# A change to a kernel

A Trainium2 kernel in raw Bass. Each change is traced through the code before it is run; then its result is given, and at the end why.

## The kernel

This version passes the check below.

~~~python
from contextlib import ExitStack
import numpy as np
import concourse.bass as bass
from concourse import mybir
BATCH, FEATS, DIM = 2048, 26, 128
HID1, HID2 = 512, 256
ONEHOT = [4, 6, 7, 9, 10, 15, 17, 19, 22, 0]
VECS = FEATS + 1
PAIRS = VECS * (VECS - 1) // 2
KT = 3
KP = PAIRS // KT
TILES = 16
P = 128
def build(nc, dense_t, ids, ids_t, tables, weights, y):
    fp32, fp32r, fp16, i32 = (mybir.dt.float32, mybir.dt.float32r, mybir.dt.float16, mybir.dt.int32)
    ALU, ACT = mybir.AluOpType, mybir.ActivationFunctionType
    TD = 2
    DUOS = TILES // TD
    DS = TD * P
    RP = 125
    GATHERED = [f for f in reversed(range(FEATS)) if f not in ONEHOT]
    NH, NG = len(ONEHOT), len(GATHERED)
    CH = [tables[f].shape[0] // RP for f in ONEHOT]
    CH_AT = [sum(CH[:n]) for n in range(NH)]
    CH_MAX = max(CH)
    assert all(tables[f].shape[0] == RP * c for f, c in zip(ONEHOT, CH)) and NG % 2 == 0
    PACKS = 2 * NH
    PW = CH_MAX // 2
    RING = 6
    RAWS, HIGHS = 3, 2
    PARTS = 2
    FG = 2
    GROUPS = NG // FG
    ROWS_RING = 6
    M1, M2 = HID1 // P, HID2 // P
    GC = VECS - 1
    HALF = 16
    BL = 32
    PAD = BL - GC
    HALVES = 2 * TD
    VEC_USES = GROUPS + HALVES
    W1 = TD
    W2 = W1 + M1
    W3 = W2 + M2
    NW = W3 + 1
    ROWS_AFTER = {}
    for j in range(GROUPS):
        ROWS_AFTER.setdefault((2 * j + 1) * (PACKS - 1) // (2 * GROUPS), []).append(j)
    TURN_AFTER = {RING - 1: 0, RING + 3: 1}
    PAIRS_AFTER = {6: 0, 11: 1}
    LAYER1_AFTER = {13: 0, 14: 1, 15: 2, 16: 3}
    LAYER2_AFTER = {18: 0, 19: 1}
    def place(v):
        return VECS - 1 - v
    def pairs_of(c, n):
        end = PAD + PAIRS - c * (c + 1) // 2
        return slice(end - 1, end - 1 - n if end > n else None, -1)
    ids_v = ids.rearrange("(p t) f -> p t f", t=TILES)
    ctx = ExitStack()
    with ctx:
        def sb(name, shape, dt=fp32):
            return ctx.enter_context(nc.sbuf_tensor(name, shape, dt))
        def bank(name):
            return ctx.enter_context(nc.psum_tensor(name, [P, 512], fp32))
        def sem(name):
            return ctx.enter_context(nc.semaphore(name))
        ids_all = sb("ids_all", [P, TILES, FEATS], i32)
        rows = sb("rows", [P, ROWS_RING, FG, TD, DIM])
        xT = sb("xT", [P, 2, DS])
        vecT = sb("vecT", [P, DS, VECS])
        parts = sb("parts", [RP, PARTS, sum(CH), DIM], fp32r)
        onehot = sb("onehot", [RP, RING, PW, DS], fp32r)
        lines = sb("lines", [33, BATCH])
        ids_i = lines[0:NH, 0:BATCH // 2].bitcast(i32)
        idsT = lines[0:NH, BATCH // 2:BATCH].bitcast(fp16)
        y_row = lines[32:33, :]
        pick = sb("pick", [NH, NH, P], fp16)
        row_f = sb("row_f", [RP, CH_MAX])
        row_8 = sb("row_8", [RP, CH_MAX])
        row_i = sb("row_i", [RP, 2 * CH_MAX], i32)
        ident = sb("ident", [P, P])
        late_len = max(2 * (PAD + PAIRS) + KT * DS + 3 * BL * GC + (M1 + M2) * DS, (RAWS + HIGHS) * CH_MAX * DIM)
        late = sb("late", [P, late_len])
        tables_at = [late[0:RP, n * CH_MAX * DIM:(n + 1) * CH_MAX * DIM] for n in range(RAWS + HIGHS)]
        raw, high = tables_at[:RAWS], tables_at[RAWS:]
        at = 0
        def late_view(n):
            nonlocal at
            at += n
            return late[:, at - n:at]
        pairs = late_view(2 * (PAD + PAIRS)).rearrange("p (t m) -> p t m", t=2)
        pairsT = late_view(KT * DS).rearrange("p (k s) -> p k s", k=KT)
        dots = late_view(2 * BL * GC).rearrange("p (t i c) -> p t i c", t=2, c=GC)
        turned = late_view(GC * BL).rearrange("p (c i) -> p c i", c=GC)
        h1 = late_view(M1 * DS).rearrange("p (m s) -> p m s", m=M1)
        h2 = late_view(M2 * DS).rearrange("p (m s) -> p m s", m=M2)
        w_all = sb("w_all", [P, weights.shape[1]])
        w1x = w_all[:, 0:HID1]
        w1x2 = w_all[:, HID1:2 * HID1]
        w1p = w_all[0:KP, 2 * HID1:(2 + KT) * HID1].rearrange("p (k n) -> p k n", k=KT)
        w2_at = (2 + KT) * HID1
        w2_sb = w_all[:, w2_at:w2_at + M1 * HID2].rearrange("p (k n) -> p k n", k=M1)
        small = w2_at + M1 * HID2
        w3_sb = w_all[:, small:small + M2]
        b1_sb = w_all[:, small + M2:small + M2 + M1]
        b2_sb = w_all[:, small + M2 + M1:small + 2 * M2 + M1]
        vec_bank = [bank(f"vec_bank{n}") for n in range(2)]
        work_bank = [bank(f"work_bank{n}") for n in range(2)]
        sum_bank = [bank(f"sum_bank{n}") for n in range(2)]
        id_bank = [bank(f"id_bank{n}") for n in range(2)]
        ids_loaded = sem("ids_loaded")
        ids_t_loaded = sem("ids_t_loaded")
        raw_loaded = [sem(f"raw_loaded{n}") for n in range(RAWS)]
        x_loaded = [sem(f"x_loaded{n}") for n in range(2)]
        weights_loaded = sem("weights_loaded")
        gathered = [sem(f"gathered{n}") for n in range(ROWS_RING)]
        ones_set, ident_set, pick_set = sem("ones_set"), sem("ident_set"), sem("pick_set")
        rows_numbered, row_f_set = sem("rows_numbered"), sem("row_f_set")
        ids_cast = sem("ids_cast")
        masked, high_set, low_set = sem("masked"), sem("high_set"), sem("low_set")
        w1x_summed = sem("w1x_summed")
        tr_filled, tr_drained = sem("tr_filled"), sem("tr_drained")
        gram_filled, gram_drained = sem("gram_filled"), sem("gram_drained")
        work_filled, work_drained = sem("work_filled"), sem("work_drained")
        sum_drained = sem("sum_drained")
        id_filled = sem("id_filled")
        x_copied = sem("x_copied")
        tile_turned, pairs_set = sem("tile_turned"), sem("pairs_set")
        pack_set, pack_done = sem("pack_set"), sem("pack_done")
        y_stored = sem("y_stored")
        block = ctx.enter_context(nc.Block())
        @block.sync
        def _(sp):
            sp.dma_start(ids_all[:], ids_v).then_inc(ids_loaded, 16)
            def load_ids_t(half):
                if half:
                    sp.wait_ge(ids_cast, half)
                cols = slice(half * BATCH // 2, (half + 1) * BATCH // 2)
                sp.dma_start(ids_i, ids_t[:, cols]).then_inc(ids_t_loaded, 16)
            def load_raw(n):
                if n >= RAWS:
                    sp.wait_ge(low_set, n - RAWS + 1)
                src = tables[ONEHOT[n]].rearrange("(p c) d -> p (c d)", c=CH[n])
                dst = raw[n % RAWS][:, 0:CH[n] * DIM]
                sp.dma_start(dst[0:120, :], src[0:120, :]).then_inc(raw_loaded[n % RAWS], 16)
                sp.dma_start(dst[120:RP, :], src[120:RP, :]).then_inc(raw_loaded[n % RAWS], 16)
            def load_x(d):
                if d >= 2:
                    sp.wait_ge(work_filled, NW * (d - 2) + W2)
                sp.dma_start(xT[:, d % 2, :], dense_t[:, d * DS:(d + 1) * DS]).then_inc(x_loaded[d % 2], 16)
            load_ids_t(0)
            for n in range(RAWS):
                load_raw(n)
            load_x(0)
            load_ids_t(1)
            for n in range(RAWS, NH):
                load_raw(n)
            sp.dma_start(w_all[:], weights).then_inc(weights_loaded, 16)
            for d in range(1, DUOS):
                load_x(d)
            sp.wait_ge(work_drained, NW * DUOS)
            sp.dma_start(y.rearrange("b o -> o b"), y_row).then_inc(y_stored, 16)
            sp.wait_ge(y_stored, 16)
        @block.gpsimd
        def _(pool):
            nc.gpsimd.memset(ident[:], 0.0).then_inc(ones_set, 1)
            nc.gpsimd.memset(pick[:], 0.0).then_inc(ones_set, 1)
            nc.gpsimd.iota(row_i[:, 0:CH_MAX], pattern=[[1, CH_MAX]], base=0, channel_multiplier=CH_MAX)
            nc.gpsimd.iota(row_i[:, CH_MAX:2 * CH_MAX], pattern=[[1, CH_MAX]], base=0, channel_multiplier=8
                           ).then_inc(rows_numbered, 1)
            pool.wait_ge(ones_set, 2)
            nc.gpsimd.affine_select(out=ident[:], in_=ident[:], compare_op=ALU.not_equal, fill=1.0, base=0,
                                    pattern=[[-1, P]], channel_multiplier=1).then_inc(ident_set, 1)
            nc.gpsimd.affine_select(out=pick[:], in_=pick[:], compare_op=ALU.not_equal, fill=1.0, base=0,
                                    pattern=[[-1, NH], [0, P]], channel_multiplier=1).then_inc(pick_set, 1)
            pool.wait_ge(ids_loaded, 16)
            for g in range(DUOS * GROUPS):
                d, j = g // GROUPS, g % GROUPS
                if g >= ROWS_RING:
                    pool.wait_ge(tr_filled, g - ROWS_RING + 1)
                for n in range(FG):
                    f = GATHERED[FG * j + n]
                    for t in range(TD):
                        nc.gpsimd.indirect_dma_start(
                            rows[:, g % ROWS_RING, n, t, :], None, tables[f],
                            bass.IndirectOffsetOnAxis(ids_all[:, TD * d + t, f:f + 1], 0)
                        ).then_inc(gathered[g % ROWS_RING], 16)
        @block.vector
        def _(dve):
            dve.wait_ge(rows_numbered, 1)
            nc.vector.tensor_copy(row_f[:], row_i[:, 0:CH_MAX]).then_inc(row_f_set, 1)
            nc.vector.tensor_copy(row_8[:], row_i[:, CH_MAX:2 * CH_MAX]).then_inc(row_f_set, 1)
            def cast_ids(half):
                dve.wait_ge(ids_t_loaded, 16 * (half + 1))
                nc.vector.tensor_copy(idsT[:, half * BATCH // 2:(half + 1) * BATCH // 2], ids_i).then_inc(ids_cast, 1)
            def split_table(n):
                size = CH[n] * DIM
                whole, top = raw[n % RAWS][:, 0:size], high[n % HIGHS][:, 0:size]
                dve.wait_ge(raw_loaded[n % RAWS], 32 * (n // RAWS + 1))
                if n >= HIGHS:
                    dve.wait_ge(high_set, n - HIGHS + 1)
                    dve.wait_ge(low_set, n - HIGHS + 1)
                nc.vector.tensor_scalar(top.bitcast(i32), whole.bitcast(i32), -4096, None, ALU.bitwise_and
                                        ).then_inc(masked, 1)
                dve.wait_ge(masked, n + 1)
                low = parts[:, 1, CH_AT[n]:CH_AT[n] + CH[n], :].rearrange("p c d -> p (c d)")
                nc.vector.tensor_tensor(low, whole, top, ALU.subtract).then_inc(low_set, 1)
            def set_pack(d, p):
                n, c0, w = p // 2, (p % 2) * (CH[p // 2] // 2), CH[p // 2] // 2
                use = PACKS * d + p
                if p % 2 == 0:
                    dve.wait_ge(id_filled, NH * d + n + 1)
                if use >= RING:
                    dve.wait_ge(pack_done, use - RING + 1)
                numbers = (row_8 if CH[n] == 8 else row_f)[:, c0:c0 + w]
                got = id_bank[(NH * d + n) % 2][0:RP, 0:DS]
                nc.vector.tensor_tensor(
                    onehot[:, use % RING, 0:w, :],
                    bass.AP(got.tensor, got.offset, [got.ap[0], [0, w], [1, DS]]),
                    bass.AP(numbers.tensor, numbers.offset, [numbers.ap[0], [1, w], [0, DS]]),
                    ALU.is_equal).then_inc(pack_set, 1)
            def turn(tile):
                dve.wait_ge(gram_drained, 2 * tile + 2)
                if tile:
                    dve.wait_ge(pairs_set, tile)
                nc.vector.transpose(turned.rearrange("p c i -> p (c i)"),
                                    dots[:, tile % 2, :, :].rearrange("p i c -> p c i")).then_inc(tile_turned, 1)
                if tile >= 2:
                    dve.wait_ge(work_filled, NW * ((tile - 2) // TD) + (tile - 2) % TD + 1)
                dve.wait_ge(tile_turned, tile + 1)
                for c in range(GC):
                    last = nc.vector.tensor_copy(pairs[:, tile % 2, pairs_of(c, c + 1)], turned[:, c, 0:c + 1])
                last.then_inc(pairs_set, 1)
            cast_ids(0)
            dve.wait_ge(row_f_set, 2)
            for n in range(NH):
                split_table(n)
                for p in range(2 * n, 2 * n + 2):
                    set_pack(0, p)
                if n == 0:
                    cast_ids(1)
            dve.wait_ge(weights_loaded, 16)
            nc.vector.tensor_tensor(w1x, w1x, w1x2, ALU.add).then_inc(w1x_summed, 1)
            for d in range(1, DUOS):
                for p in range(PACKS):
                    set_pack(d, p)
                    if p in TURN_AFTER:
                        turn(TD * (d - 1) + TURN_AFTER[p])
            for t in range(TD):
                turn(TD * (DUOS - 1) + t)
        @block.scalar
        def _(act):
            def set_high(n):
                act.wait_ge(masked, n + 1)
                nc.scalar.copy(parts[:, 0, CH_AT[n]:CH_AT[n] + CH[n], :].rearrange("p c d -> p (c d)"),
                               high[n % HIGHS][:, 0:CH[n] * DIM]).then_inc(high_set, 1)
            def copy_x(d):
                act.wait_ge(x_loaded[d % 2], 16 * (d // 2 + 1))
                if d:
                    act.wait_ge(gram_filled, 2 * TD * d)
                nc.scalar.copy(vecT[:, :, place(0)], xT[:, d % 2, :]).then_inc(x_copied, 1)
            def drain_sum(d, n):
                use = NH * d + n
                act.wait_ge(pack_done, 2 * use + 2)
                nc.scalar.copy(vecT[:, :, place(ONEHOT[n] + 1)], sum_bank[use % 2][:, 0:DS]).then_inc(sum_drained, 1)
            def drain_rows(d, j):
                use = GROUPS * d + j
                low, high_place = (place(GATHERED[FG * j + n] + 1) for n in range(FG))
                act.wait_ge(tr_filled, use + 1)
                nc.scalar.copy(vecT[:, :, low:high_place + 1:high_place - low].rearrange("d s v -> d v s"),
                               vec_bank[(VEC_USES * d + j) % 2][:].rearrange("d (v s) -> d v s", v=FG)
                               ).then_inc(tr_drained, 1)
            def drain_gram(d, t, h):
                tile, use = TD * d + t, VEC_USES * d + GROUPS + 2 * t + h
                if h == 0 and tile >= 2:
                    act.wait_ge(tile_turned, tile - 1)
                act.wait_ge(gram_filled, 2 * tile + h + 1)
                nc.scalar.copy(dots[:, tile % 2, h * HALF:(h + 1) * HALF, :],
                               vec_bank[use % 2][:, 0:HALF * GC].rearrange("p (i f) -> p i f", f=GC)
                               ).then_inc(gram_drained, 1)
            def drain_pairs(d, t):
                use = NW * d + t
                act.wait_ge(work_filled, use + 1)
                nc.scalar.copy(pairsT[0:KP, :, t * P:(t + 1) * P],
                               work_bank[use % 2][0:KP, 0:KT * P].rearrange("m (b s) -> m b s", b=KT)
                               ).then_inc(work_drained, 1)
            def drain_unit(d, at, m, h, b):
                if d == 0 and at == W1 and m == 0:
                    act.wait_ge(weights_loaded, 16)
                use = NW * d + at + m
                act.wait_ge(work_filled, use + 1)
                nc.scalar.activation(h[:, m, :], work_bank[use % 2][:, 0:DS], ACT.Relu,
                                     bias=b[:, m:m + 1]).then_inc(work_drained, 1)
            def drain_y(d):
                use = NW * d + W3
                act.wait_ge(work_filled, use + 1)
                nc.scalar.copy(y_row.rearrange("o (p t) -> o t p", t=TILES)[:, TD * d:TD * (d + 1), :],
                               work_bank[use % 2][0:1, 0:DS].rearrange("o (t p) -> o t p", t=TD)
                               ).then_inc(work_drained, 1)
            def drain_mlp(d, p):
                if p in PAIRS_AFTER:
                    drain_pairs(d, PAIRS_AFTER[p])
                if p in LAYER1_AFTER:
                    drain_unit(d, W1, LAYER1_AFTER[p], h1, b1_sb)
                if p in LAYER2_AFTER:
                    drain_unit(d, W2, LAYER2_AFTER[p], h2, b2_sb)
            for n in range(HIGHS):
                set_high(n)
            for d in range(DUOS):
                if d:
                    copy_x(d)
                for p in range(PACKS):
                    if d == 0 and p % 2 == 0 and p // 2 + HIGHS < NH:
                        set_high(p // 2 + HIGHS)
                    if p % 2:
                        drain_sum(d, p // 2)
                    for j in ROWS_AFTER.get(p, []):
                        drain_rows(d, j)
                    if d:
                        drain_mlp(d - 1, p)
                    elif p == 1:
                        copy_x(0)
                for t in range(TD):
                    for h in range(2):
                        drain_gram(d, t, h)
                    if d and t == 0:
                        drain_y(d - 1)
            for p in range(PACKS):
                drain_mlp(DUOS - 1, p)
            drain_y(DUOS - 1)
        @block.tensor
        def _(pe):
            def spread_ids(use):
                d, n = use // NH, use % NH
                if d >= DUOS:
                    return
                if use >= 2:
                    pe.wait_ge(pack_set, 2 * (use - 1))
                nc.tensor.matmul(id_bank[use % 2][:, 0:DS], pick[:, n, :],
                                 idsT[:, d * DS:(d + 1) * DS], start=True, stop=True).then_inc(id_filled, 1)
            def lookup(d, p):
                n, c0, w = p // 2, (p % 2) * (CH[p // 2] // 2), CH[p // 2] // 2
                use, into = PACKS * d + p, NH * d + n
                if d == 0 and p % 2 == 0:
                    pe.wait_ge(high_set, n + 1)
                    pe.wait_ge(low_set, n + 1)
                if p % 2 == 0 and into >= 2:
                    pe.wait_ge(sum_drained, into - 1)
                pe.wait_ge(pack_set, use + 1)
                for c in range(w):
                    for part in range(PARTS):
                        last = nc.tensor.matmul(sum_bank[into % 2][:, 0:DS],
                                                parts[:, part, CH_AT[n] + c0 + c, :], onehot[:, use % RING, c, :],
                                                start=(p % 2 == 0 and c == 0 and part == 0),
                                                stop=(p % 2 == 1 and c == w - 1 and part == PARTS - 1))
                last.then_inc(pack_done, 1)
            def free_vec(use):
                d, j = (use - 2) // VEC_USES, (use - 2) % VEC_USES
                if use >= 2 and j < GROUPS:
                    pe.wait_ge(tr_drained, GROUPS * d + j + 1)
                elif use >= 2:
                    pe.wait_ge(gram_drained, HALVES * d + j - GROUPS + 1)
            def transpose_rows(d, j):
                use, into = GROUPS * d + j, VEC_USES * d + j
                pe.wait_ge(gathered[use % ROWS_RING], 16 * FG * TD * (use // ROWS_RING + 1))
                free_vec(into)
                for n in range(FG):
                    for t in range(TD):
                        last = nc.tensor.transpose(vec_bank[into % 2][:, (n * TD + t) * P:(n * TD + t + 1) * P],
                                                   rows[:, use % ROWS_RING, n, t, :], ident[:])
                last.then_inc(tr_filled, 1)
            def gram(d, t, h):
                into = VEC_USES * d + GROUPS + 2 * t + h
                free_vec(into)
                for i in range(HALF):
                    for j in range(4):
                        s = t * P + BL * j + h * HALF + i
                        last = nc.tensor.matmul(vec_bank[into % 2][BL * j:BL * j + GC, i * GC:(i + 1) * GC],
                                                vecT[:, s, 0:GC], vecT[:, s, 1:VECS], start=True, stop=True)
                last.then_inc(gram_filled, 1)
            def free_work(use):
                if use >= 2:
                    pe.wait_ge(work_drained, use - 1)
            def transpose_pairs(d, t):
                use = NW * d + t
                pe.wait_ge(pairs_set, TD * d + t + 1)
                free_work(use)
                for b in range(KT):
                    last = nc.tensor.transpose(work_bank[use % 2][0:KP, b * P:(b + 1) * P],
                                               pairs[:, t, PAD + b * KP:PAD + (b + 1) * KP], ident[:])
                last.then_inc(work_filled, 1)
            def layer1(d, m):
                use = NW * d + W1 + m
                free_work(use)
                cols, out = slice(m * P, (m + 1) * P), work_bank[use % 2][:, 0:DS]
                nc.tensor.matmul(out, w1x[:, cols], xT[:, d % 2, :], start=True, stop=False)
                if m == 0:
                    pe.wait_ge(work_drained, NW * d + W1)
                for b in range(KT):
                    last = nc.tensor.matmul(out, w1p[:, b, cols], pairsT[0:KP, b, :],
                                            start=False, stop=(b == KT - 1))
                last.then_inc(work_filled, 1)
            def layer2(d, m):
                use = NW * d + W2 + m
                free_work(use)
                if m == 0:
                    pe.wait_ge(work_drained, NW * d + W2)
                for b in range(M1):
                    last = nc.tensor.matmul(work_bank[use % 2][:, 0:DS], w2_sb[:, b, m * P:(m + 1) * P],
                                            h1[:, b, :], start=(b == 0), stop=(b == M1 - 1))
                last.then_inc(work_filled, 1)
            def layer3(d):
                use = NW * d + W3
                pe.wait_ge(work_drained, use)
                for b in range(M2):
                    last = nc.tensor.matmul(work_bank[use % 2][0:1, 0:DS], w3_sb[:, b:b + 1], h2[:, b, :],
                                            start=(b == 0), stop=(b == M2 - 1))
                last.then_inc(work_filled, 1)
            def mlp(d, p):
                if p in PAIRS_AFTER:
                    transpose_pairs(d, PAIRS_AFTER[p])
                if p in LAYER1_AFTER:
                    layer1(d, LAYER1_AFTER[p])
                if p in LAYER2_AFTER:
                    layer2(d, LAYER2_AFTER[p])
            pe.wait_ge(pick_set, 1)
            pe.wait_ge(ids_cast, 1)
            spread_ids(0)
            spread_ids(1)
            pe.wait_ge(ident_set, 1)
            for d in range(DUOS):
                if d == 1:
                    pe.wait_ge(w1x_summed, 1)
                for p in range(PACKS):
                    if p % 2:
                        if NH * d + p // 2 + 2 == 4 * NH:
                            pe.wait_ge(ids_cast, 2)
                        spread_ids(NH * d + p // 2 + 2)
                    lookup(d, p)
                    for j in ROWS_AFTER.get(p, []):
                        transpose_rows(d, j)
                    if d:
                        mlp(d - 1, p)
                pe.wait_ge(sum_drained, NH * (d + 1))
                pe.wait_ge(tr_drained, GROUPS * (d + 1))
                pe.wait_ge(x_copied, d + 1)
                for t in range(TD):
                    for h in range(2):
                        gram(d, t, h)
                    if d and t == 0:
                        layer3(d - 1)
            for p in range(PACKS):
                mlp(DUOS - 1, p)
            layer3(DUOS - 1)
def kernel(**inputs):
    import concourse.bacc as bacc
    from concourse.bass_utils import run_bass_kernel_spmd
    nc = bacc.Bacc("TRN2", target_bir_lowering=False, num_devices=1)
    arrays, aps = {}, {}
    def add(name, a):
        a = np.ascontiguousarray(a)
        arrays[f"in_{name}"] = a
        aps[name] = nc.dram_tensor(f"in_{name}", a.shape, mybir.dt.from_np(a.dtype), kind="ExternalInput").ap()
    dense, ids = np.asarray(inputs["r_dense_features"]), np.asarray(inputs["ids"])
    add("dense_t", dense.reshape(P, TILES, DIM).transpose(2, 1, 0).reshape(DIM, BATCH))
    add("ids", ids)
    add("ids_t", ids.reshape(P, TILES, FEATS)[:, :, ONEHOT].transpose(2, 1, 0).reshape(len(ONEHOT), BATCH))
    for f in range(FEATS):
        add(f"tbl_{f}", inputs[f"tbl_{f}"])
    w1, w2, w3 = (np.asarray(inputs[f"W_top{n}"]) for n in (1, 2, 3))
    w1p = np.zeros((P, KT, HID1), w1.dtype)
    w1p[:KP] = w1[P:P + PAIRS].reshape(KT, KP, HID1).transpose(1, 0, 2)
    add("weights", np.concatenate([
        w1[0:P], w1[P + PAIRS:P + PAIRS + P], w1p.reshape(P, KT * HID1),
        w2.reshape(HID1 // P, P, HID2).transpose(1, 0, 2).reshape(P, HID1 // P * HID2),
        w3.reshape(HID2 // P, P).T, np.asarray(inputs["b_top1"]).reshape(HID1 // P, P).T,
        np.asarray(inputs["b_top2"]).reshape(HID2 // P, P).T], axis=1))
    y = nc.dram_tensor("out_y", (BATCH, 1), mybir.dt.float32, kind="ExternalOutput").ap()
    build(nc, aps["dense_t"], aps["ids"], aps["ids_t"], [aps[f"tbl_{f}"] for f in range(FEATS)], aps["weights"], y)
    return run_bass_kernel_spmd(nc, [arrays], core_ids=[0]).results[0]["out_y"]
~~~

## The check

Each version is built for the chip and then run in the instruction-level simulator with its race detector on. The run must end, and the outputs must be finite and agree with the reference within bounds. A version can fail by a data race, a semaphore race, a deadlock, NaN or inf, wrong values, a read of memory that it has not written, or a refusal by the build. The simulator fills memory that was never written with NaN and refuses most reads of bytes that still belong to an earlier tile. The race detector takes semaphore waits and drains, with what follows from them, as order. Queue order serves between TensorE's matmuls and transposes, except in the row-tile case below; on another engine it does not order a compute instruction's write after an earlier compute instruction's read, whatever the distance. It also counts as data races, when nothing orders them, two engines on one PSUM bank and 32-partition quadrant, reads included; two matmuls from different row tiles of one tiling mode into one bank and quadrant; and two Pool instructions in which different Q7 cores both read or both write the same 16 partitions, the cores being counted from each operand's start partition. A wait on an engine's compute instruction covers its earlier compute instructions. Most reads of SBUF or PSUM bytes last written under another tensor's name are refused, padding included.

## Change 1, to the kernel above

~~~diff
--- before.py
+++ after.py
@@ -4,7 +4,7 @@
 from concourse import mybir
 BATCH, FEATS, DIM = 2048, 26, 128
 HID1, HID2 = 512, 256
-ONEHOT = [4, 6, 7, 9, 10, 15, 17, 19, 22, 0]
+ONEHOT = [4, 6, 7, 9, 10, 15, 17, 19]
 VECS = FEATS + 1
 PAIRS = VECS * (VECS - 1) // 2
 KT = 3
@@ -38,18 +38,25 @@
     BL = 32
     PAD = BL - GC
     HALVES = 2 * TD
-    VEC_USES = GROUPS + HALVES
-    W1 = TD
-    W2 = W1 + M1
-    W3 = W2 + M2
-    NW = W3 + 1
+    XS = 4
     ROWS_AFTER = {}
     for j in range(GROUPS):
         ROWS_AFTER.setdefault((2 * j + 1) * (PACKS - 1) // (2 * GROUPS), []).append(j)
-    TURN_AFTER = {RING - 1: 0, RING + 3: 1}
-    PAIRS_AFTER = {6: 0, 11: 1}
-    LAYER1_AFTER = {13: 0, 14: 1, 15: 2, 16: 3}
-    LAYER2_AFTER = {18: 0, 19: 1}
+    TURN_AFTER = {RING - 1: (2, 1), RING + 7: (1, 0)}
+    PAIRS_AFTER = {3: (2, 1), 13: (1, 0)}
+    LAYER1_AFTER = {4: [(0, 0), (0, 1), (0, 2)], 5: [(0, 3), (1, 0), (1, 1)], 6: [(1, 2), (1, 3), (2, 0)],
+                    7: [(2, 1), (2, 2), (2, 3)], 8: [(3, 0), (3, 1)], 9: [(3, 2), (3, 3)]}
+    LAYER2_AFTER = {10: [(0, 0), (0, 1), (0, 2)], 11: [(0, 3), (1, 0), (1, 1)], 12: [(1, 2), (1, 3)]}
+    LAYER3_AFTER = 15
+    NW = TD + M1 + M2 + 1
+    def pairs_at(d, t):
+        return NW * d + 1 if t else max(NW * d - 1, 0)
+    def layer1_at(d, m):
+        return NW * d + 2 + m
+    def layer2_at(d, m):
+        return NW * d + 2 + M1 + m
+    def layer3_at(d):
+        return NW * (d + 1) - (d == DUOS - 1)
     def place(v):
         return VECS - 1 - v
     def pairs_of(c, n):
@@ -66,14 +73,13 @@
             return ctx.enter_context(nc.semaphore(name))
         ids_all = sb("ids_all", [P, TILES, FEATS], i32)
         rows = sb("rows", [P, ROWS_RING, FG, TD, DIM])
-        xT = sb("xT", [P, 2, DS])
-        vecT = sb("vecT", [P, DS, VECS])
+        xT = sb("xT", [P, XS, DS])
+        vecT = sb("vecT", [P, 2, DS, VECS])
         parts = sb("parts", [RP, PARTS, sum(CH), DIM], fp32r)
         onehot = sb("onehot", [RP, RING, PW, DS], fp32r)
-        lines = sb("lines", [33, BATCH])
-        ids_i = lines[0:NH, 0:BATCH // 2].bitcast(i32)
-        idsT = lines[0:NH, BATCH // 2:BATCH].bitcast(fp16)
-        y_row = lines[32:33, :]
+        lines = sb("lines", [65, BATCH], fp16)
+        idsT = lines[0:NH, :]
+        y_half = [lines[32 * (h + 1):32 * (h + 1) + 1, :].bitcast(fp32) for h in range(2)]
         pick = sb("pick", [NH, NH, P], fp16)
         row_f = sb("row_f", [RP, CH_MAX])
         row_8 = sb("row_8", [RP, CH_MAX])
@@ -95,6 +101,7 @@
         h1 = late_view(M1 * DS).rearrange("p (m s) -> p m s", m=M1)
         h2 = late_view(M2 * DS).rearrange("p (m s) -> p m s", m=M2)
         w_all = sb("w_all", [P, weights.shape[1]])
+        ids_i = w_all[0:NH, 0:BATCH].bitcast(i32)
         w1x = w_all[:, 0:HID1]
         w1x2 = w_all[:, HID1:2 * HID1]
         w1p = w_all[0:KP, 2 * HID1:(2 + KT) * HID1].rearrange("p (k n) -> p k n", k=KT)
@@ -104,14 +111,14 @@
         w3_sb = w_all[:, small:small + M2]
         b1_sb = w_all[:, small + M2:small + M2 + M1]
         b2_sb = w_all[:, small + M2 + M1:small + 2 * M2 + M1]
-        vec_bank = [bank(f"vec_bank{n}") for n in range(2)]
+        vec_bank, gram_bank = bank("vec_bank"), bank("gram_bank")
         work_bank = [bank(f"work_bank{n}") for n in range(2)]
         sum_bank = [bank(f"sum_bank{n}") for n in range(2)]
         id_bank = [bank(f"id_bank{n}") for n in range(2)]
         ids_loaded = sem("ids_loaded")
         ids_t_loaded = sem("ids_t_loaded")
         raw_loaded = [sem(f"raw_loaded{n}") for n in range(RAWS)]
-        x_loaded = [sem(f"x_loaded{n}") for n in range(2)]
+        x_loaded = [sem(f"x_loaded{n}") for n in range(XS)]
         weights_loaded = sem("weights_loaded")
         gathered = [sem(f"gathered{n}") for n in range(ROWS_RING)]
         ones_set, ident_set, pick_set = sem("ones_set"), sem("ident_set"), sem("pick_set")
@@ -132,11 +139,7 @@
         @block.sync
         def _(sp):
             sp.dma_start(ids_all[:], ids_v).then_inc(ids_loaded, 16)
-            def load_ids_t(half):
-                if half:
-                    sp.wait_ge(ids_cast, half)
-                cols = slice(half * BATCH // 2, (half + 1) * BATCH // 2)
-                sp.dma_start(ids_i, ids_t[:, cols]).then_inc(ids_t_loaded, 16)
+            sp.dma_start(ids_i, ids_t).then_inc(ids_t_loaded, 16)
             def load_raw(n):
                 if n >= RAWS:
                     sp.wait_ge(low_set, n - RAWS + 1)
@@ -145,22 +148,23 @@
                 sp.dma_start(dst[0:120, :], src[0:120, :]).then_inc(raw_loaded[n % RAWS], 16)
                 sp.dma_start(dst[120:RP, :], src[120:RP, :]).then_inc(raw_loaded[n % RAWS], 16)
             def load_x(d):
-                if d >= 2:
-                    sp.wait_ge(work_filled, NW * (d - 2) + W2)
-                sp.dma_start(xT[:, d % 2, :], dense_t[:, d * DS:(d + 1) * DS]).then_inc(x_loaded[d % 2], 16)
-            load_ids_t(0)
+                if d >= XS:
+                    sp.wait_ge(work_filled, layer1_at(d - XS, M1 - 1) + 1)
+                sp.dma_start(xT[:, d % XS, :], dense_t[:, d * DS:(d + 1) * DS]).then_inc(x_loaded[d % XS], 16)
             for n in range(RAWS):
                 load_raw(n)
             load_x(0)
-            load_ids_t(1)
             for n in range(RAWS, NH):
                 load_raw(n)
+            sp.wait_ge(ids_cast, 1)
             sp.dma_start(w_all[:], weights).then_inc(weights_loaded, 16)
             for d in range(1, DUOS):
                 load_x(d)
             sp.wait_ge(work_drained, NW * DUOS)
-            sp.dma_start(y.rearrange("b o -> o b"), y_row).then_inc(y_stored, 16)
-            sp.wait_ge(y_stored, 16)
+            for h in range(2):
+                sp.dma_start(y.rearrange("(p h t) o -> h p (t o)", p=P, h=2)[h:h + 1],
+                             y_half[h].rearrange("o (p t) -> o p t", p=P)).then_inc(y_stored, 16)
+            sp.wait_ge(y_stored, 32)
         @block.gpsimd
         def _(pool):
             nc.gpsimd.memset(ident[:], 0.0).then_inc(ones_set, 1)
@@ -190,9 +194,6 @@
             dve.wait_ge(rows_numbered, 1)
             nc.vector.tensor_copy(row_f[:], row_i[:, 0:CH_MAX]).then_inc(row_f_set, 1)
             nc.vector.tensor_copy(row_8[:], row_i[:, CH_MAX:2 * CH_MAX]).then_inc(row_f_set, 1)
-            def cast_ids(half):
-                dve.wait_ge(ids_t_loaded, 16 * (half + 1))
-                nc.vector.tensor_copy(idsT[:, half * BATCH // 2:(half + 1) * BATCH // 2], ids_i).then_inc(ids_cast, 1)
             def split_table(n):
                 size = CH[n] * DIM
                 whole, top = raw[n % RAWS][:, 0:size], high[n % HIGHS][:, 0:size]
@@ -220,34 +221,34 @@
                     bass.AP(numbers.tensor, numbers.offset, [numbers.ap[0], [1, w], [0, DS]]),
                     ALU.is_equal).then_inc(pack_set, 1)
             def turn(tile):
-                dve.wait_ge(gram_drained, 2 * tile + 2)
+                dve.wait_ge(gram_drained, 2 * (tile + 1))
                 if tile:
                     dve.wait_ge(pairs_set, tile)
                 nc.vector.transpose(turned.rearrange("p c i -> p (c i)"),
                                     dots[:, tile % 2, :, :].rearrange("p i c -> p c i")).then_inc(tile_turned, 1)
                 if tile >= 2:
-                    dve.wait_ge(work_filled, NW * ((tile - 2) // TD) + (tile - 2) % TD + 1)
+                    dve.wait_ge(work_filled, pairs_at(tile // TD - 1, tile % TD) + 1)
                 dve.wait_ge(tile_turned, tile + 1)
                 for c in range(GC):
                     last = nc.vector.tensor_copy(pairs[:, tile % 2, pairs_of(c, c + 1)], turned[:, c, 0:c + 1])
                 last.then_inc(pairs_set, 1)
-            cast_ids(0)
+            dve.wait_ge(ids_t_loaded, 16)
+            nc.vector.tensor_copy(idsT, ids_i).then_inc(ids_cast, 1)
             dve.wait_ge(row_f_set, 2)
             for n in range(NH):
                 split_table(n)
                 for p in range(2 * n, 2 * n + 2):
                     set_pack(0, p)
-                if n == 0:
-                    cast_ids(1)
             dve.wait_ge(weights_loaded, 16)
             nc.vector.tensor_tensor(w1x, w1x, w1x2, ALU.add).then_inc(w1x_summed, 1)
-            for d in range(1, DUOS):
+            for d in range(1, DUOS + 2):
                 for p in range(PACKS):
-                    set_pack(d, p)
+                    if d < DUOS:
+                        set_pack(d, p)
                     if p in TURN_AFTER:
-                        turn(TD * (d - 1) + TURN_AFTER[p])
-            for t in range(TD):
-                turn(TD * (DUOS - 1) + t)
+                        lag, t = TURN_AFTER[p]
+                        if 0 <= d - lag < DUOS:
+                            turn(TD * (d - lag) + t)
         @block.scalar
         def _(act):
             def set_high(n):
@@ -255,79 +256,80 @@
                 nc.scalar.copy(parts[:, 0, CH_AT[n]:CH_AT[n] + CH[n], :].rearrange("p c d -> p (c d)"),
                                high[n % HIGHS][:, 0:CH[n] * DIM]).then_inc(high_set, 1)
             def copy_x(d):
-                act.wait_ge(x_loaded[d % 2], 16 * (d // 2 + 1))
-                if d:
-                    act.wait_ge(gram_filled, 2 * TD * d)
-                nc.scalar.copy(vecT[:, :, place(0)], xT[:, d % 2, :]).then_inc(x_copied, 1)
+                act.wait_ge(x_loaded[d % XS], 16 * (d // XS + 1))
+                if d >= 2:
+                    act.wait_ge(gram_filled, HALVES * (d - 1))
+                nc.scalar.copy(vecT[:, d % 2, :, place(0)], xT[:, d % XS, :]).then_inc(x_copied, 1)
             def drain_sum(d, n):
                 use = NH * d + n
                 act.wait_ge(pack_done, 2 * use + 2)
-                nc.scalar.copy(vecT[:, :, place(ONEHOT[n] + 1)], sum_bank[use % 2][:, 0:DS]).then_inc(sum_drained, 1)
+                nc.scalar.copy(vecT[:, d % 2, :, place(ONEHOT[n] + 1)], sum_bank[use % 2][:, 0:DS]).then_inc(sum_drained, 1)
             def drain_rows(d, j):
                 use = GROUPS * d + j
                 low, high_place = (place(GATHERED[FG * j + n] + 1) for n in range(FG))
                 act.wait_ge(tr_filled, use + 1)
-                nc.scalar.copy(vecT[:, :, low:high_place + 1:high_place - low].rearrange("d s v -> d v s"),
-                               vec_bank[(VEC_USES * d + j) % 2][:].rearrange("d (v s) -> d v s", v=FG)
+                nc.scalar.copy(vecT[:, d % 2, :, low:high_place + 1:high_place - low].rearrange("d s v -> d v s"),
+                               vec_bank[:].rearrange("d (v s) -> d v s", v=FG)
                                ).then_inc(tr_drained, 1)
             def drain_gram(d, t, h):
-                tile, use = TD * d + t, VEC_USES * d + GROUPS + 2 * t + h
+                tile = TD * d + t
                 if h == 0 and tile >= 2:
                     act.wait_ge(tile_turned, tile - 1)
                 act.wait_ge(gram_filled, 2 * tile + h + 1)
                 nc.scalar.copy(dots[:, tile % 2, h * HALF:(h + 1) * HALF, :],
-                               vec_bank[use % 2][:, 0:HALF * GC].rearrange("p (i f) -> p i f", f=GC)
+                               gram_bank[:, 0:HALF * GC].rearrange("p (i f) -> p i f", f=GC)
                                ).then_inc(gram_drained, 1)
             def drain_pairs(d, t):
-                use = NW * d + t
+                use = pairs_at(d, t)
                 act.wait_ge(work_filled, use + 1)
                 nc.scalar.copy(pairsT[0:KP, :, t * P:(t + 1) * P],
                                work_bank[use % 2][0:KP, 0:KT * P].rearrange("m (b s) -> m b s", b=KT)
                                ).then_inc(work_drained, 1)
-            def drain_unit(d, at, m, h, b):
-                if d == 0 and at == W1 and m == 0:
+            def drain_unit(d, use, m, h, b):
+                if use == layer1_at(0, 0):
                     act.wait_ge(weights_loaded, 16)
-                use = NW * d + at + m
                 act.wait_ge(work_filled, use + 1)
                 nc.scalar.activation(h[:, m, :], work_bank[use % 2][:, 0:DS], ACT.Relu,
                                      bias=b[:, m:m + 1]).then_inc(work_drained, 1)
             def drain_y(d):
-                use = NW * d + W3
+                use = layer3_at(d)
                 act.wait_ge(work_filled, use + 1)
-                nc.scalar.copy(y_row.rearrange("o (p t) -> o t p", t=TILES)[:, TD * d:TD * (d + 1), :],
+                t0 = TD * d % (TILES // 2)
+                nc.scalar.copy(y_half[2 * d // DUOS].rearrange("o (p t) -> o t p", p=P)[:, t0:t0 + TD, :],
                                work_bank[use % 2][0:1, 0:DS].rearrange("o (t p) -> o t p", t=TD)
                                ).then_inc(work_drained, 1)
-            def drain_mlp(d, p):
-                if p in PAIRS_AFTER:
-                    drain_pairs(d, PAIRS_AFTER[p])
-                if p in LAYER1_AFTER:
-                    drain_unit(d, W1, LAYER1_AFTER[p], h1, b1_sb)
-                if p in LAYER2_AFTER:
-                    drain_unit(d, W2, LAYER2_AFTER[p], h2, b2_sb)
+            def drain_layers(d, p):
+                for m, b in LAYER1_AFTER.get(p, []):
+                    if b == KT:
+                        drain_unit(d, layer1_at(d, m), m, h1, b1_sb)
+                for m, b in LAYER2_AFTER.get(p, []):
+                    if b == M1 - 1:
+                        drain_unit(d, layer2_at(d, m), m, h2, b2_sb)
+                if p == LAYER3_AFTER:
+                    drain_y(d)
             for n in range(HIGHS):
                 set_high(n)
-            for d in range(DUOS):
-                if d:
+            for d in range(DUOS + 2):
+                if 0 < d < DUOS:
                     copy_x(d)
                 for p in range(PACKS):
                     if d == 0 and p % 2 == 0 and p // 2 + HIGHS < NH:
                         set_high(p // 2 + HIGHS)
-                    if p % 2:
-                        drain_sum(d, p // 2)
-                    for j in ROWS_AFTER.get(p, []):
-                        drain_rows(d, j)
-                    if d:
-                        drain_mlp(d - 1, p)
-                    elif p == 1:
+                    if d < DUOS:
+                        if p % 2:
+                            drain_sum(d, p // 2)
+                        for j in ROWS_AFTER.get(p, []):
+                            drain_rows(d, j)
+                    if d == 0 and p == 1:
                         copy_x(0)
-                for t in range(TD):
-                    for h in range(2):
-                        drain_gram(d, t, h)
-                    if d and t == 0:
-                        drain_y(d - 1)
-            for p in range(PACKS):
-                drain_mlp(DUOS - 1, p)
-            drain_y(DUOS - 1)
+                    if 1 <= d <= DUOS and p % 4 == 3:
+                        drain_gram(d - 1, p // 8, p // 4 % 2)
+                    if p in PAIRS_AFTER:
+                        lag, t = PAIRS_AFTER[p]
+                        if 0 <= d - lag < DUOS:
+                            drain_pairs(d - lag, t)
+                    if d >= 2:
+                        drain_layers(d - 2, p)
         @block.tensor
         def _(pe):
             def spread_ids(use):
@@ -354,104 +356,103 @@
                                                 start=(p % 2 == 0 and c == 0 and part == 0),
                                                 stop=(p % 2 == 1 and c == w - 1 and part == PARTS - 1))
                 last.then_inc(pack_done, 1)
-            def free_vec(use):
-                d, j = (use - 2) // VEC_USES, (use - 2) % VEC_USES
-                if use >= 2 and j < GROUPS:
-                    pe.wait_ge(tr_drained, GROUPS * d + j + 1)
-                elif use >= 2:
-                    pe.wait_ge(gram_drained, HALVES * d + j - GROUPS + 1)
             def transpose_rows(d, j):
-                use, into = GROUPS * d + j, VEC_USES * d + j
+                use = GROUPS * d + j
                 pe.wait_ge(gathered[use % ROWS_RING], 16 * FG * TD * (use // ROWS_RING + 1))
-                free_vec(into)
+                if use:
+                    pe.wait_ge(tr_drained, use)
                 for n in range(FG):
                     for t in range(TD):
-                        last = nc.tensor.transpose(vec_bank[into % 2][:, (n * TD + t) * P:(n * TD + t + 1) * P],
+                        last = nc.tensor.transpose(vec_bank[:, (n * TD + t) * P:(n * TD + t + 1) * P],
                                                    rows[:, use % ROWS_RING, n, t, :], ident[:])
                 last.then_inc(tr_filled, 1)
-            def gram(d, t, h):
-                into = VEC_USES * d + GROUPS + 2 * t + h
-                free_vec(into)
-                for i in range(HALF):
+            def gram(d, p):
+                t, h, part = p // 8, p // 4 % 2, p % 4
+                if p == 0:
+                    pe.wait_ge(sum_drained, NH * (d + 1))
+                    pe.wait_ge(tr_drained, GROUPS * (d + 1))
+                    pe.wait_ge(x_copied, d + 1)
+                if part == 0 and (d or p):
+                    pe.wait_ge(gram_drained, HALVES * d + p // 4)
+                for i in range(part * HALF // 4, (part + 1) * HALF // 4):
                     for j in range(4):
-                        s = t * P + BL * j + h * HALF + i
-                        last = nc.tensor.matmul(vec_bank[into % 2][BL * j:BL * j + GC, i * GC:(i + 1) * GC],
-                                                vecT[:, s, 0:GC], vecT[:, s, 1:VECS], start=True, stop=True)
-                last.then_inc(gram_filled, 1)
+                        last = nc.tensor.matmul(gram_bank[BL * j:BL * j + GC, i * GC:(i + 1) * GC],
+                                                vecT[:, d % 2, t * P + BL * j + h * HALF + i, 0:GC],
+                                                vecT[:, d % 2, t * P + BL * j + h * HALF + i, 1:VECS],
+                                                start=True, stop=True)
+                if part == 3:
+                    last.then_inc(gram_filled, 1)
             def free_work(use):
                 if use >= 2:
                     pe.wait_ge(work_drained, use - 1)
             def transpose_pairs(d, t):
-                use = NW * d + t
+                use = pairs_at(d, t)
                 pe.wait_ge(pairs_set, TD * d + t + 1)
                 free_work(use)
                 for b in range(KT):
                     last = nc.tensor.transpose(work_bank[use % 2][0:KP, b * P:(b + 1) * P],
                                                pairs[:, t, PAD + b * KP:PAD + (b + 1) * KP], ident[:])
                 last.then_inc(work_filled, 1)
-            def layer1(d, m):
-                use = NW * d + W1 + m
-                free_work(use)
+            def layer1(d, m, b):
+                use = layer1_at(d, m)
                 cols, out = slice(m * P, (m + 1) * P), work_bank[use % 2][:, 0:DS]
-                nc.tensor.matmul(out, w1x[:, cols], xT[:, d % 2, :], start=True, stop=False)
-                if m == 0:
-                    pe.wait_ge(work_drained, NW * d + W1)
-                for b in range(KT):
-                    last = nc.tensor.matmul(out, w1p[:, b, cols], pairsT[0:KP, b, :],
-                                            start=False, stop=(b == KT - 1))
-                last.then_inc(work_filled, 1)
-            def layer2(d, m):
-                use = NW * d + W2 + m
-                free_work(use)
-                if m == 0:
-                    pe.wait_ge(work_drained, NW * d + W2)
-                for b in range(M1):
-                    last = nc.tensor.matmul(work_bank[use % 2][:, 0:DS], w2_sb[:, b, m * P:(m + 1) * P],
-                                            h1[:, b, :], start=(b == 0), stop=(b == M1 - 1))
-                last.then_inc(work_filled, 1)
+                if b == 0:
+                    free_work(use)
+                    nc.tensor.matmul(out, w1x[:, cols], xT[:, d % XS, :], start=True, stop=False)
+                    return
+                if m == 0 and b == 1:
+                    pe.wait_ge(work_drained, pairs_at(d, 1) + 1)
+                last = nc.tensor.matmul(out, w1p[:, b - 1, cols], pairsT[0:KP, b - 1, :], start=False, stop=(b == KT))
+                if b == KT:
+                    last.then_inc(work_filled, 1)
+            def layer2(d, m, b):
+                use = layer2_at(d, m)
+                if b == 0:
+                    free_work(use)
+                if m == 0 and b == 0:
+                    pe.wait_ge(work_drained, layer1_at(d, M1 - 1) + 1)
+                last = nc.tensor.matmul(work_bank[use % 2][:, 0:DS], w2_sb[:, b, m * P:(m + 1) * P],
+                                        h1[:, b, :], start=(b == 0), stop=(b == M1 - 1))
+                if b == M1 - 1:
+                    last.then_inc(work_filled, 1)
             def layer3(d):
-                use = NW * d + W3
+                use = layer3_at(d)
                 pe.wait_ge(work_drained, use)
                 for b in range(M2):
                     last = nc.tensor.matmul(work_bank[use % 2][0:1, 0:DS], w3_sb[:, b:b + 1], h2[:, b, :],
                                             start=(b == 0), stop=(b == M2 - 1))
                 last.then_inc(work_filled, 1)
-            def mlp(d, p):
-                if p in PAIRS_AFTER:
-                    transpose_pairs(d, PAIRS_AFTER[p])
-                if p in LAYER1_AFTER:
-                    layer1(d, LAYER1_AFTER[p])
-                if p in LAYER2_AFTER:
-                    layer2(d, LAYER2_AFTER[p])
+            def layers(d, p):
+                for m, b in LAYER1_AFTER.get(p, []):
+                    layer1(d, m, b)
+                for m, b in LAYER2_AFTER.get(p, []):
+                    layer2(d, m, b)
+                if p == LAYER3_AFTER:
+                    layer3(d)
             pe.wait_ge(pick_set, 1)
             pe.wait_ge(ids_cast, 1)
             spread_ids(0)
             spread_ids(1)
+            nc.tensor.matmul(gram_bank[:], pick[:, 0, :], idsT[:, 0:512], start=True, stop=True)
             pe.wait_ge(ident_set, 1)
-            for d in range(DUOS):
-                if d == 1:
+            for d in range(DUOS + 2):
+                if d == 2:
                     pe.wait_ge(w1x_summed, 1)
                 for p in range(PACKS):
-                    if p % 2:
-                        if NH * d + p // 2 + 2 == 4 * NH:
-                            pe.wait_ge(ids_cast, 2)
-                        spread_ids(NH * d + p // 2 + 2)
-                    lookup(d, p)
-                    for j in ROWS_AFTER.get(p, []):
-                        transpose_rows(d, j)
-                    if d:
-                        mlp(d - 1, p)
-                pe.wait_ge(sum_drained, NH * (d + 1))
-                pe.wait_ge(tr_drained, GROUPS * (d + 1))
-                pe.wait_ge(x_copied, d + 1)
-                for t in range(TD):
-                    for h in range(2):
-                        gram(d, t, h)
-                    if d and t == 0:
-                        layer3(d - 1)
-            for p in range(PACKS):
-                mlp(DUOS - 1, p)
-            layer3(DUOS - 1)
+                    if d < DUOS:
+                        if p % 2:
+                            spread_ids(NH * d + p // 2 + 2)
+                        lookup(d, p)
+                        for j in ROWS_AFTER.get(p, []):
+                            transpose_rows(d, j)
+                    if 1 <= d <= DUOS:
+                        gram(d - 1, p)
+                    if p in PAIRS_AFTER:
+                        lag, t = PAIRS_AFTER[p]
+                        if 0 <= d - lag < DUOS:
+                            transpose_pairs(d - lag, t)
+                    if d >= 2:
+                        layers(d - 2, p)
 def kernel(**inputs):
     import concourse.bacc as bacc
     from concourse.bass_utils import run_bass_kernel_spmd
~~~

### Trace

1. Hunks, in order.
   - `ONEHOT` drops 22 and 0: NH=8, NG=18, PACKS=16, GROUPS=9.
   - The schedule tables and the `*_at` numbering of `work_bank` uses are new, with NW=9.
   - `xT` gets four slots and `vecT` two. `lines` becomes fp16 [65, 2048], holding `idsT` and two `y_half` rows. `ids_i` moves into `w_all`.
   - `vec_bank` becomes one bank and `gram_bank` one bank.
   - SP does one id load, a wait on `ids_cast`, and two y stores.
   - DVE does one cast and lagged turns over `d` 1..9.
   - ACT and PE loops run to DUOS+2. Gram is spread over 16 packs and layers over p=4..15. A filler matmul into `gram_bank` is added.

2. Are the use numbers a permutation, met in order? `pairs_at(0,0)`=0, `pairs_at(0,1)`=1, layer 1 is 2..5, layer 2 is 6,7, `pairs_at(1,0)`=8, `layer3_at(0)`=9, `pairs_at(1,1)`=10, layer 1 is 11..14.
   - PE, outer d=1, p=13: use 0. Outer 2: p=3 use 1, p=4..9 uses 2..5, p=10..12 uses 6,7, p=13 use 8, p=15 use 9.
   - Outer 9: 64 at p=3, 65..68, 69, 70, nothing at p=13, then `layer3_at(7)`=72-1=71. In total 72 uses, which equals `NW * DUOS`.
   - ACT drains pairs, then layers, per p, with units at the p where b is last (5,6,7,9,11,12). The order is the same.

3. `work_bank` reuse: use 3 opens at p=5 after `free_work(3)` waits `work_drained` 2, and that bank's use 1 is drained. Use 8 waits 7. Layer 3 use 9 waits 9, so h2 (use 7) is ready. Layer 1 b=1 waits `pairs_at(d,1)+1`=9d+2, both halves of `pairsT`. Open accumulation groups straddle lookups and gram, but those write other banks, so no start flag clears them.

4. Can `pairsT`, `h1` or `h2` be overwritten early? `drain_pairs(d+1,0)` waits `work_filled` 9d+9. That transpose is issued after layer 1 of d on PE, whose matmuls complete in order per the Trainium skill's TensorE page. `h1` for d+1 waits a fill behind layer 2 of d. `h2` for d+1 waits a fill behind layer 3 of d. All are ordered.

5. Turns: tile 0 at outer 1 p=13, tile 1 at outer 2 p=5, tile 2 at outer 2 p=13, ..., tile 14 at outer 8, tile 15 at outer 9 p=5.
   - Sequential, so `tile_turned` and `pairs_set` counts match.
   - `pairs` slot reuse: tile 2 waits `pairs_at(0,0)+1`=1; tile 3 waits `pairs_at(0,1)+1`=2. Correct.
   - `dots` reuse: tile 3, h=0 waits `tile_turned` 2, meaning tile 1 turned.

6. Deadlock between PE p=3 and DVE p=5? `set_pack(2,5)` needs `pack_done` 32 (all of outer 1) and `id_filled` 19, and `spread_ids(18)` is issued at outer 2 p=1, before PE stops at p=3. The turn needs `gram_drained` 4, drained at outer 1's p=7 to p=15 passages on the lagged schedule. For p=13: `set_pack(d,13)` needs `pack_done` 16d+8 and spread 8d+6, issued at p=9; its turn needs the gram half of p=7. PE reaches both before it waits at p=13. ACT at p=11 waits on the p=5 turn only. No cycle.

7. Gram: `gram_bank` part 0 waits `gram_drained` 4d+p//4: 0 skipped, 1, 2, 3, 4. Only part 3 increments. So ACT reads and PE writes of the bank alternate. `vec_bank` use u waits `tr_drained` u. Bank count is 1+1+2+2+2=8.

8. Does ACT read unwritten rows? Gram writes 26 of every 32 partitions and `drain_gram` reads all 128. The added `nc.tensor.matmul(gram_bank[:], pick[:, 0, :], idsT[:, 0:512]...)` writes all 128×512 first, under that name, after `pick_set` and `ids_cast`. It contracts 8 rows starting at partition 0; later ones contract 128 from row 0, so no differing row tiles of one mode. This closes it.

9. `vecT[d%2]`: gram(d-2) is its last reader. `copy_x(d)` waits `gram_filled` 4(d-1), and the following ACT drains sit behind that wait. Gram(d) waits `sum_drained` 8(d+1), `tr_drained` 9(d+1) and `x_copied` d+1, each reached when ACT ends outer d. `copy_x(0)` runs at p=1.

10. `xT`: load 4 waits `layer1_at(0,3)+1`=6. Layer 1 of d=0 reads no later, and `copy_x(0)` precedes gram(0) by `x_copied`. PE gets there at outer 2 p=9; ACT needs slot 4 at outer 4.

11. `ids_i` lies in `w_all[0:8, 0:2048]`, and w_all is 3592 wide. The cast waits `ids_t_loaded`, and the weight load waits `ids_cast`. `idsT` is partitions 0..7, written whole. PE reads weights only after `w1x_summed` at outer 2, which follows `weights_loaded`.

12. `late` aliasing: `dots` is first written after `gram_filled`, which follows PE's waits on `low_set` 8 and `high_set` 8. DVE's `pairs` write follows `gram_drained`. Ordered.

13. y: t0 is 0,2,4,6 in half 0 for d=0..3, then again in half 1; each half gets 4×256=1024 values. The store maps b=16p+8h+t, matching `dense.reshape(P, TILES, DIM)`. Source and destination are both [1,128,8], and 32 is the full count of two DMAs. Starts at partitions 32 and 64 are quadrant starts.

14. Gather: pairs (25,24), (23,22), (21,20), (18,16), ..., (1,0) all give rising places. `ROWS_AFTER` holds all nine.

15. SBUF space, with CH all 8: 1664+12288+4096+55296+65536+24576+4096+2048+128+512+22056+14368=206664 bytes, against about 208 KiB usable. A remaining table with CH=10 gives 150848+1024·66=218432, too much. The table sizes are not printed. The old version would hold at most sum(CH)=85 with CH_MAX 10, so at most two such tables could exist, and two were dropped. Not settled.

16. Weighing: every ordering question closed. The riskiest new access is the read of `gram_bank` padding, closed by the filler matmul. The open point is whether the doubled `vecT` fits, which turns on the unseen sizes of the kept tables. The forecast is a pass, with a build refusal for space as the main alternative.

Verdict before the run: it passes the check (chance of passing: 79 in 100).

### Result

The version passed the check. It also gave the right result on a Trainium2 chip.

## Why change 1 passed

A near version read memory that it had not written, or went out of bounds:

~~~text
RuntimeError: Attempt to read data for psum tensor gram_bank (id: 2) accessed memory that's partially uninitialized
~~~

From that version to this one:

~~~diff
--- before.py
+++ after.py
@@ -434,4 +434,5 @@
             spread_ids(0)
             spread_ids(1)
+            nc.tensor.matmul(gram_bank[:], pick[:, 0, :], idsT[:, 0:512], start=True, stop=True)
             pe.wait_ge(ident_set, 1)
             for d in range(DUOS + 2):
~~~

The fragile place is the new dedicated `gram_bank`. Each gram matmul writes `gram_bank[BL * j:BL * j + GC, ...]`, 26 of every 32 partitions. `drain_gram` reads `gram_bank[:, 0:HALF * GC]`, all 128 partitions of columns 0 to 415. Six partitions per quadrant are therefore read without any gram matmul having written them.

The added matmul writes `gram_bank[:]` whole, 128 by 512, from finite operands. It follows the waits on `pick_set` and `ids_cast` and precedes every gram. ACT's `gram_filled` wait covers it, since a wait on an engine's compute instruction covers its earlier compute instructions.

Without that line the near version stopped with "psum tensor gram_bank ... partially uninitialized". The only differing line is that matmul, so the unwritten partitions are the cause. The rule comes from the check and the message: most reads need every byte they cover last written under that tensor's name.

In the earlier kernel gram shared both `vec_bank` tensors with `transpose_rows`, whose four 128-column transposes had already filled all 128 partitions; splitting the banks removed that cover. The padding values never reach `pairs`, because the copies take `turned[:, c, 0:c + 1]`, at most 26 rows. The near version on a chip: not run.

The trace in hindsight. The forecast was right. Step 8 decided it: the 26-of-32 write, the full read and the filler matmul.

Three details are false. Step 10's "slot 4 at outer 4" should be slot 0, since `d % XS` with `XS = 4` gives 0. Step 6 says `set_pack(2,5)` needs "`id_filled` 19"; that wait stands under `if p % 2 == 0`, so `set_pack(2,4)` makes it. Step 6 also puts `gram_drained` 4 at "p=7 to p=15"; the four drains run at p=3, 7, 11 and 15. None changes a conclusion.

Step 15 rested on table sizes that are not printed, and its "at most two such tables" assumes the others have CH=8. The pass settles that the version fits.

To carry over. When PSUM work moves to a bank of its own, compare the partitions its matmuls write with those its drain reads, and find who now first writes the rest; another user of the old shared bank may have been filling the padding.
